# A change to a kernel

A Trainium2 kernel in Tile for eight cores. Each change is traced through the code before it is run; then its result is given, and at the end why.

## The inputs

From the reference program:

~~~python
kernel_name = 'mk_conv_seq_d2_conv_nchw192_8c7def'
~~~

The reference program's inputs, by name, type and shape, before any split over the cores:

~~~text
x: bfloat16 [16, 192, 56, 56]
L0_conv_norm1_g: bfloat16 [192]
L0_conv_norm1_b: bfloat16 [192]
L0_conv_qkv_w: bfloat16 [192, 576]
L0_conv_qkv_b: bfloat16 [576]
L0_conv_proj_w: bfloat16 [192, 192]
L0_conv_proj_b: bfloat16 [192]
L0_conv_rel_bias: bfloat16 [169, 6]
L0_conv_norm2_g: bfloat16 [192]
L0_conv_norm2_b: bfloat16 [192]
L0_conv_fc1_w: bfloat16 [192, 768]
L0_conv_fc1_b: bfloat16 [768]
L0_conv_fc2_w: bfloat16 [768, 192]
L0_conv_fc2_b: bfloat16 [192]
L1_conv_w1: bfloat16 [48, 192]
L1_conv_gamma: bfloat16 [48]
L1_conv_beta: bfloat16 [48]
L1_conv_running_mean: bfloat16 [48]
L1_conv_running_var: bfloat16 [48]
L1_conv_w2: bfloat16 [1728, 48]
L1_conv_b2: bfloat16 [1728]
L1_conv_bias: bfloat16 [192]
~~~

## The kernel

This version passes the check below.

~~~python
from contextlib import ExitStack
import ml_dtypes
import numpy as np
from concourse import bass, mybir
from concourse.libnrt import (
    PhysicalAddress,
    get_dma_mask_from_physical,
    logical_to_physical_core_id,
)
F32 = mybir.dt.float32
BF16 = mybir.dt.bfloat16
AF = mybir.ActivationFunctionType
ALU = mybir.AluOpType
AX = mybir.AxisListType
C = 192
NT = 392
HW = 3136
NEG = -1.0e30
NSS = 8
XB = 4
SBUF0 = 6
SCALE = 32 ** -0.5
PAY = 3 + 84
LO, HI, FULL = slice(0, 64), slice(64, 128), slice(0, 128)
HALF = (LO, HI)
def input_shard_spec():
    return {}
def dap(t, offset, dims):
    return bass.AP(tensor=t.tensor if isinstance(t, bass.AP) else t, offset=offset, ap=[list(d) for d in dims])
def masks():
    out = np.zeros((128, 2, 8, 49), np.float32)
    last = np.array([0, 0, 0, 0, 1, 1, 1])
    row = np.repeat(last, 7)
    col = np.tile(last, 7)
    for half in range(2):
        q = slice(64 * half, 64 * half + 49)
        out[q, 0, 7] = np.where(col[:, None] != col[None, :], NEG, 0.0)
        for w in range(8):
            out[q, 1, w] = np.where(row[:, None] != row[None, :], NEG, 0.0)
    return out[:, :, [0, 4, 1, 5, 2, 6, 3, 7]]
class Body:
    def __init__(self, tc, ins, outs):
        self.tc = tc
        self.nc = tc.nc
        self.ins = ins
        self.outs = outs
        self.st = {}
    def setup(self, ctx):
        tc, nc, ins = self.tc, self.nc, self.ins
        ent = ctx.enter_context
        self.wp = wp = ent(tc.sbuf_pool(name="wp", bufs=1))
        self.psG = ent(tc.psum_pool(name="psG", bufs=4))
        self.psS = ent(tc.psum_pool(name="psS", bufs=4))
        self.xp = ent(tc.sbuf_pool(name="xp", bufs=XB))
        self.r4 = ent(tc.sbuf_pool(name="r4", bufs=4))
        self.wk = ent(tc.sbuf_pool(name="wk", bufs=2))
        self.w1p = ent(tc.sbuf_pool(name="w1p", bufs=2))
        self.ownp = ent(tc.sbuf_pool(name="ownp", bufs=2))
        sctx = ExitStack()
        sp = sctx.enter_context(tc.sbuf_pool(name="setup", bufs=1))
        cst = np.zeros((128, 512), np.float32)
        cst[:, 0:128] = np.eye(128)
        cst[0:64, 128:192] = 1.0
        cst[64:128, 192:256] = 1.0
        cst[:49, 256:305] = np.eye(49)[::-1]
        cst[0, 320:322] = 1.0
        flg = np.zeros((8, 128), np.float32)
        flg[7] = 1.0
        cstd = nc.inline_tensor(cst.astype(ml_dtypes.bfloat16))
        flgd = nc.inline_tensor(flg)
        mskd = nc.inline_tensor(masks().reshape(128, -1))
        def row(tile_ap, key, eng):
            eng.dma_start(out=tile_ap, in_=dap(ins[key], 0, [[192, 1], [64, 3], [0, 2], [1, 64]]))
        vnames = ("L0_conv_norm1_b", "L0_conv_norm2_g", "L0_conv_norm2_b", "L0_conv_proj_b", "L0_conv_fc2_b", "L1_conv_bias")
        va = sp.tile([1, 3, 2, 64], BF16, name="va")
        vt = sp.tile([6, 3, 2, 64], BF16, name="vt")
        csb = wp.tile([128, 512], BF16, name="csb")
        wq = sp.tile([128, 3, 576], BF16, name="wq")
        wf1 = sp.tile([128, 3, 768], BF16, name="wf1")
        wsrc = lambda key, cols: dap(ins[key], 0, [[cols, 64], [64 * cols, 3], [1, cols]])
        row(va[:], "L0_conv_norm1_g", nc.sync)
        nc.scalar.dma_start(out=csb[:], in_=cstd[:, :])
        nc.sync.dma_start(out=wq[LO], in_=wsrc("L0_conv_qkv_w", 576))
        nc.scalar.dma_start(out=wq[HI], in_=wsrc("L0_conv_qkv_w", 576))
        for i, k in enumerate(vnames):
            row(vt[i : i + 1], k, nc.gpsimd)
        self.pid = nc.sync.partition_id()
        self.load(0)
        qbr = sp.tile([1, 576], BF16, name="qbr")
        nc.scalar.dma_start(out=qbr[:], in_=dap(ins["L0_conv_qkv_b"], 0, [[576, 1], [1, 576]]))
        tk = sp.tile([49, 7, 7, 6], BF16, name="tk")
        for r in range(7):
            nc.gpsimd.dma_start(
                out=tk[7 * r : 7 * r + 7].rearrange("p a b h -> p a (b h)"),
                in_=dap(ins["L0_conv_rel_bias"], 78 * r, [[6, 7], [78, 7], [1, 42]]),
            )
        self.load(1)
        self.flag = wp.tile([128, 1], F32, name="flag")
        nc.sync.dma_start(out=self.flag[:], in_=flgd[bass.ds(self.pid, 1), :].rearrange("o p -> p o"))
        msk = sp.tile([128, 2, 8, 49], F32, name="msk")
        nc.sync.dma_start(out=msk[:].rearrange("p v w k -> p (v w k)"), in_=mskd[:, :])
        self.wpj = wp.tile([96, 2, 192], BF16, name="wpj")
        nc.sync.dma_start(out=self.wpj[:], in_=dap(ins["L0_conv_proj_w"], 0, [[192, 96], [96 * 192, 2], [1, 192]]))
        self.load(2)
        for h in range(2):
            nc.sync.dma_start(out=wf1[HALF[h]], in_=wsrc("L0_conv_fc1_w", 768))
        f1r = sp.tile([1, 768], BF16, name="f1r")
        nc.sync.dma_start(out=f1r[:], in_=dap(ins["L0_conv_fc1_b"], 0, [[768, 1], [1, 768]]))
        self.wf2 = wp.tile([128, 6, 192], BF16, name="wf2")
        nc.sync.dma_start(out=self.wf2[:], in_=dap(ins["L0_conv_fc2_w"], 0, [[192, 128], [128 * 192, 6], [1, 192]]))
        w1b = sp.tile([48, 192], BF16, name="w1b")
        nc.sync.dma_start(out=w1b[:], in_=ins["L1_conv_w1"][:, :])
        w2b = sp.tile([128, 3, 4, 48], BF16, name="w2b")
        b2t = sp.tile([128, 3, 4], BF16, name="b2t")
        for h in range(2):
            nc.sync.dma_start(
                out=w2b[64 * h : 64 * h + 64].rearrange("p c t r -> p c (t r)"),
                in_=dap(ins["L1_conv_w2"], 0, [[432, 64], [432 * 64, 3], [1, 192]]),
            )
            nc.sync.dma_start(out=b2t[64 * h : 64 * h + 64], in_=dap(ins["L1_conv_b2"], 0, [[9, 64], [576, 3], [1, 4]]))
        bnr = sp.tile([4, 48], BF16, name="bnr")
        for i, k in enumerate(("gamma", "beta", "running_mean", "running_var")):
            nc.sync.dma_start(out=bnr[i : i + 1], in_=dap(ins["L1_conv_" + k], 0, [[48, 1], [1, 48]]))
        for t in range(3, min(XB, NSS)):
            self.load(t)
        self.csb = csb
        self.ident = csb[:, 0:128]
        self.ones = csb[:, 128:256]
        J = csb[0:49, 256:305]
        one1 = csb[0:1, 320:321]
        self.eps = wp.tile([128, 1], F32, name="eps")
        nc.vector.memset(self.eps[:], 1e-5)
        self.qt = [wp.tile([128, 8, 64], BF16, name=f"qt{i}") for i in range(6)]
        self.y1 = [wp.tile([128, 4, 3, 2, 64], BF16, name=f"y1_{i}") for i in range(2)]
        self.P = [wp.tile([128, 3, 4, 128], BF16, name=f"P_{i}") for i in range(2)]
        self.cv = [wp.tile([128, 3, 9, 57], BF16, name=f"cv{i}") for i in range(3)]
        self.pl2 = [wp.tile([128, 3, 2], F32, name=f"pl2_{i}") for i in range(2)]
        self.t4 = [wp.tile([49, 2, 2], BF16, name=f"t4_{i}") for i in range(2)]
        for t in self.y1:
            nc.gpsimd.memset(t[:].rearrange("p w c a k -> p (w c a) k")[:, :, 49:64], 0.0)
        for t in self.qt:
            nc.vector.memset(t[:, :, 49:64], 0.0)
        va_ps = self.psG.tile([128, 1024], BF16, name="psG")
        for ch in range(3):
            nc.tensor.transpose(va_ps[:, 2 * ch : 2 * ch + 1], va[:, ch].rearrange("p a b -> p (a b)"), one1)
        g1 = wp.tile([128, 3, 1], F32, name="g1")
        nc.vector.tensor_copy(g1[:], va_ps[:, 0:6].rearrange("p (c v) -> p c v", c=3)[:, :, 0:1])
        def fold(w, g, cols, name):
            gw = wp.tile([128, 3, cols], BF16, name="gw" + name)
            n = cols // 2
            for ch in range(3):
                nc.vector.tensor_scalar(gw[:, ch], w[:, ch], g(ch), None, ALU.mult)
            for h in range(2):
                m = self.bG()
                for ch in range(3):
                    nc.tensor.matmul(m[:, 0:n], self.ones, gw[:, ch, h * n : h * n + n], start=ch == 0, stop=ch == 2)
                for ch in range(3):
                    nc.vector.scalar_tensor_tensor(
                        gw[:, ch, h * n : h * n + n], m[:, 0:n], -1.0 / C, gw[:, ch, h * n : h * n + n], ALU.mult, ALU.add
                    )
            return gw
        with tc.high_priority():
            self.A0(0, nc.vector)
        self.wqk = fold(wq, lambda ch: g1[:, ch], 576, "q")
        def bmm(out, w, c0, n, vi, row):
            for ch in range(3):
                nc.tensor.matmul(out, w[0:64, ch, c0 : c0 + n], vecb[0:64, ch, vi : vi + 1], start=ch == 0, stop=False)
            nc.tensor.matmul(out, row[0:1, c0 : c0 + n], one1, start=False, stop=True)
        vps = self.psG.tile([128, 1024], BF16, name="psG")
        for ch in range(3):
            nc.tensor.transpose(vps[:, 8 * ch : 8 * ch + 6], vt[:, ch].rearrange("p a b -> p (a b)"), csb[0:6, 0:6])
        vv = vps[:, 0:24].rearrange("p (c v) -> p c v", c=3)[:, :, 0:6]
        vecb = wp.tile([128, 3, 6], BF16, name="vecb")
        vecf = wp.tile([128, 3, 6], F32, name="vecf")
        nc.vector.tensor_copy(vecb[:], vv)
        nc.vector.tensor_copy(vecf[:], vv)
        self.f2b = vecf[:, :, 4]
        self.cb = vecf[:, :, 5]
        self.qkb = wp.tile([128, 4], F32, name="qkb")
        vbp = wp.tile([96, 2], BF16, name="vbp")
        def biases():
            bps = self.bG()
            cols = lambda t, c, n, p: bmm(bps[p : p + n, t : t + 1], wq, c, n, 0, qbr)
            for t, c in ((0, 0), (1, 192)):
                cols(t, c, 128, 0)
            for t, c in ((2, 128), (3, 320)):
                for p in (0, 64):
                    cols(t, c, 64, p)
            for t, c in ((4, 384), (5, 480)):
                cols(t, c, 96, 0)
            qk = lambda v: v.rearrange("p (t c) -> p c t", c=2)
            nc.scalar.activation(qk(self.qkb[:])[:, 0], qk(bps[:, 0:4])[:, 0], AF.Copy, scale=SCALE)
            nc.scalar.copy(qk(self.qkb[:])[:, 1], qk(bps[:, 0:4])[:, 1])
            nc.scalar.copy(vbp[:], bps[0:96, 4:6])
        def tables():
            for t in self.P:
                nc.gpsimd.memset(t[:].rearrange("p h w (a k) -> p (h w a) k", a=2)[:, :, 49:64], 0.0)
            tps = self.bS()
            nc.vector.memset(tps[:, 0:147], 0.0)
            tkf = tk[:].rearrange("p a b h -> p (a b) h")
            for hp in range(3):
                for ab in range(2):
                    nc.tensor.matmul(
                        tps[64 * ab : 64 * ab + 49, hp * 49 : hp * 49 + 49], tkf[:, :, hp + 3 * ab], J, start=True, stop=True
                    )
            self.tab = wp.tile([128, 3, 8, 49], BF16, name="tab")
            mm = sp.tile([128, 1, 8, 49], F32, name="mm")
            nc.vector.scalar_tensor_tensor(
                mm[:].rearrange("p o w k -> p (o w k)"), msk[:, 1].rearrange("p w k -> p (w k)"), self.flag[:],
                msk[:, 0].rearrange("p w k -> p (w k)"), ALU.mult, ALU.add,
            )
            tv = tps[:, 0:147].rearrange("p (s o k) -> p s o k", o=1, k=49).broadcast_to([128, 3, 8, 49])
            nc.vector.tensor_tensor(self.tab[:], tv, mm[:].broadcast_to([128, 3, 8, 49]), ALU.add)
            pps = self.bG()
            self.pjb = wp.tile([128, 3], F32, name="pjb")
            for ch in range(3):
                for h in range(2):
                    for a in range(2):
                        nc.tensor.matmul(
                            pps[64 * h : 64 * h + 64, ch : ch + 1], self.wpj[:, a, ch * 64 : ch * 64 + 64],
                            vbp[:, a : a + 1], start=a == 0, stop=a == 1,
                        )
            nc.vector.tensor_tensor(self.pjb[:], pps[:, 0:3], vecf[:, :, 3], ALU.add)
        def rest():
            for t in self.cv:
                nc.gpsimd.memset(t[:, :, :, 0:1], 0.0)
            for t in self.pl2:
                nc.gpsimd.memset(t[:], 0.0)
            for t in self.t4:
                nc.gpsimd.memset(t[:, 0], 1.0)
                nc.gpsimd.memset(t[:, 1], 0.0)
            self.wf1p = fold(wf1, lambda ch: vecf[:, ch, 1:2], 768, "f")
            fps = self.bG()
            for m in range(6):
                bmm(fps[:, m : m + 1], wf1, 128 * m, 128, 2, f1r)
            self.f1bp = wp.tile([128, 6], F32, name="f1bp")
            nc.vector.tensor_copy(self.f1bp[:], fps[:, 0:6])
        def routing():
            w1d = sp.tile([48, 3, 2, 64], BF16, name="w1d")
            for h in range(2):
                nc.gpsimd.tensor_copy(w1d[:, :, h], w1b[:].rearrange("p (c f) -> p c f", c=3))
            w2c = sp.tile([128, 3, 4, 49], BF16, name="w2c")
            nc.gpsimd.tensor_copy(w2c[:, :, :, 0:48], w2b[:])
            nc.gpsimd.tensor_copy(w2c[:, :, :, 48], b2t[:])
            self.w1T = wp.tile([128, 3, 48], F32, name="w1T")
            t1 = self.psG.tile([128, 1024], BF16, name="psG")
            for ch in range(3):
                nc.tensor.transpose(
                    t1[:, ch * 48 : ch * 48 + 48], w1d[:, ch].rearrange("p a b -> p (a b)"), csb[0:48, 0:48]
                )
            nc.scalar.copy(self.w1T[:], t1[:, 0:144].rearrange("p (c r) -> p c r", c=3))
            self.w2T = wp.tile([49, 3, 4, 128], BF16, name="w2T")
            for ch in range(3):
                t2 = self.psG.tile([128, 1024], BF16, name="psG")
                for t in range(4):
                    nc.tensor.transpose(t2[0:49, t * 128 : t * 128 + 128], w2c[:, ch, t], self.ident)
                nc.scalar.copy(self.w2T[:, ch], t2[0:49, 0:512].rearrange("p (t c) -> p t c", t=4))
            bnt = self.psG.tile([128, 1024], BF16, name="psG")
            nc.tensor.transpose(bnt[0:48, 0:4], bnr[:], csb[0:4, 0:4])
            bn = wp.tile([48, 4], F32, name="bn")
            nc.scalar.copy(bn[:], bnt[0:48, 0:4])
            self.bnA = wp.tile([48, 1], F32, name="bnA")
            self.bnB = wp.tile([48, 1], F32, name="bnB")
            rs = wp.tile([48, 1], F32, name="bnrs")
            nc.scalar.activation(rs[:], bn[:, 3:4], AF.Ln, bias=self.eps[0:48])
            nc.scalar.activation(rs[:], rs[:], AF.Exp, scale=-0.5)
            nc.vector.tensor_tensor(rs[:], rs[:], bn[:, 0:1], ALU.mult)
            nc.vector.scalar_tensor_tensor(self.bnB[:], bn[:, 2:3], -1.0, rs[:], ALU.mult, ALU.mult)
            nc.vector.tensor_tensor(self.bnB[:], self.bnB[:], bn[:, 1:2], ALU.add)
            nc.vector.tensor_scalar(self.bnA[:], rs[:], 1.0 / HW, None, ALU.mult)
            self.pidp = nc.gpsimd.partition_id()
            self.pidv = nc.vector.partition_id()
            sctx.close()
        return biases, tables, rest, routing
    def bG(self):
        return self.psG.tile([128, 512], F32, name="psG")
    def warm(self, n):
        b = self.bG()
        for _ in range(n):
            self.nc.tensor.matmul(b[:], self.ident, self.csb[:], start=True, stop=True)
    def bS(self):
        return self.psS.tile([128, 512], F32, name="psS")
    def load(self, t):
        nc = self.nc
        x = self.xp.tile([128, 3, 7, 56], BF16, name="x")
        xd = self.ins["x"]
        r0 = self.pid * 7 + 3
        r1 = ((self.pid + 1) % 8) * 7
        for h in range(2):
            for d0, n, r in ((0, 4, r0), (4, 3, r1)):
                src = xd[2 * t + h, :, bass.ds(r, n), :].rearrange("(c p) r w -> p c (r w)", p=64)
                nc.sync.dma_start(out=x[64 * h : 64 * h + 64, :, d0 : d0 + n].rearrange("p c r w -> p c (r w)"), in_=src)
        self.st[t] = {"x": x}
    def sums(self, xw, eng, xeng=None, act=False):
        sq = self.wk.tile([128, 8, 3, 49], BF16, name="sq")
        xs = self.wk.tile([128, 8, 49], BF16, name="xs")
        ss = self.wk.tile([128, 8, 49], BF16, name="ss")
        xeng = xeng or eng
        xeng.tensor_tensor(xs[:], xw[:, :, 0], xw[:, :, 1], ALU.add)
        xeng.tensor_tensor(xs[:], xs[:], xw[:, :, 2], ALU.add)
        if act:
            self.nc.scalar.activation(sq[:], xw[:], AF.Square)
        else:
            eng.tensor_tensor(sq[:], xw[:], xw[:], ALU.mult)
        eng.tensor_tensor(ss[:], sq[:, :, 0], sq[:, :, 1], ALU.add)
        eng.tensor_tensor(ss[:], ss[:], sq[:, :, 2], ALU.add)
        return xs, ss
    def var(self, xs, ss):
        nc = self.nc
        m2 = self.wk.tile([128, NT], F32, name="m2")
        pm, pq = self.bG(), self.bG()
        nc.tensor.matmul(pm[:, 0:NT], self.ones, xs[:].rearrange("p w k -> p (w k)"), start=True, stop=True)
        nc.scalar.activation(m2[:], pm[:, 0:NT], AF.Square, scale=1.0 / C)
        nc.tensor.matmul(pq[:, 0:NT], self.ones, ss[:].rearrange("p w k -> p (w k)"), start=True, stop=True)
        nc.vector.scalar_tensor_tensor(m2[:], pq[:, 0:NT], 1.0 / C, m2[:], ALU.mult, ALU.subtract)
        nc.vector.tensor_scalar(m2[:], m2[:], 0.0, 1e-5, ALU.max, ALU.add)
        return m2
    def rstd(self, m2):
        nc = self.nc
        nc.scalar.activation(m2[:], m2[:], AF.Ln)
        r = self.wk.tile([128, 8, 1, 49], BF16, name="rstd")
        nc.scalar.activation(r[:].rearrange("p w o k -> p (w o k)"), m2[:], AF.Exp, scale=-0.5)
        return r
    def norm(self, xw, m2, y):
        r = self.rstd(m2)
        self.nc.vector.tensor_tensor(y, xw[:], r[:].broadcast_to([128, 8, 3, 49]), ALU.mult)
    def A0(self, t, eng):
        nc = self.nc
        d = self.st[t]
        x = d.pop("x")
        xw = self.r4.tile([128, 8, 3, 49], BF16, name="xw")
        xr = x[:].rearrange("p c r w -> p (c r) w")
        wr = xw[:].rearrange("p w c (r k) -> p w (c r) k", r=7)
        eng.tensor_copy(wr[:, 0:7], xr[:, :, 3:52].rearrange("p a (w k) -> p w a k", w=7))
        eng.tensor_copy(wr[:, 7, :, 0:4], xr[:, :, 52:56])
        eng.tensor_copy(wr[:, 7, :, 4:7], xr[:, :, 0:3])
        d["xw"] = xw
        d["s1"] = self.sums(xw, eng)
    def A0m(self, t):
        self.st[t]["m1"] = self.var(*self.st[t].pop("s1"))
    def A1r(self, t):
        self.st[t]["r1"] = self.rstd(self.st[t].pop("m1"))
    def A1y(self, t):
        d = self.st[t]
        y, r = self.y1[t % 2], d.pop("r1")
        for AB in range(2):
            w = slice(4 * AB, 4 * AB + 4)
            self.nc.vector.tensor_tensor(y[:, :, :, AB, 0:49], d["xw"][:, w], r[:, w].broadcast_to([128, 4, 3, 49]), ALU.mult)
    def A1(self, t, vev=None):
        nc = self.nc
        d = self.st[t]
        y = self.y1[t % 2]
        yv = y[:].rearrange("p w c a k -> p a w c k")
        q = [self.qt[3 * (t % 2) + i] for i in range(3)]
        k = [self.wk.tile([128, NT], BF16, name=f"k{i}") for i in range(3)]
        for T in range(2):
            b = [self.bG(), self.bG()]
            for ch in range(3):
                for s in range(2):
                    nc.tensor.matmul(
                        b[s][:, 0:NT], self.wqk[HALF[s], ch, 192 * T : 192 * T + 128], yv[HALF[s], :, :, ch, 0:49],
                        start=ch == 0, stop=ch == 2,
                    )
            if T == 0:
                for s in range(2):
                    nc.scalar.activation(
                        q[s][:, :, 0:49], b[s][:, 0:NT].rearrange("p (w k) -> p w k", w=8), AF.Identity, bias=self.qkb[:, 0:1],
                        scale=SCALE,
                    )
            yield
        for s in range(2):
            nc.scalar.activation(k[s][:], b[s][:, 0:NT], AF.Identity, bias=self.qkb[:, 1:2])
        b = [self.bG(), self.bG()]
        for ch in range(3):
            for s in range(2):
                for T in range(2):
                    o = 64 * (s ^ T)
                    nc.tensor.matmul(
                        b[T][o : o + 64, 0:NT], self.wqk[HALF[s], ch, 192 * T + 128 : 192 * T + 192], yv[HALF[s], :, :, ch, 0:49],
                        start=ch == 0, stop=ch == 2,
                    )
        yield
        nc.scalar.activation(
            q[2][:, :, 0:49], b[0][:, 0:NT].rearrange("p (w k) -> p w k", w=8), AF.Identity, bias=self.qkb[:, 2:3], scale=SCALE
        )
        for s in range(2):
            nc.scalar.activation(k[2][HALF[s]], b[1][HALF[1 - s], 0:NT], AF.Identity, bias=self.qkb[HALF[s], 3:4])
        V = [self.wk.tile([128, 4, 192], BF16, name=f"v{s}") for s in range(2)]
        d.update(q=q, k=k, V=V)
        for g in range(2):
            b = [self.bG(), self.bG()]
            for p2 in range(2):
                for ch in range(3):
                    for s in range(2):
                        rows = y[HALF[s], 2 * g + p2, ch].rearrange("p a k -> p (a k)")
                        nc.tensor.matmul(
                            b[s][:, 192 * p2 : 192 * p2 + 192], rows, self.wqk[HALF[s], ch, 384:576], start=ch == 0, stop=ch == 2
                        )
            for s in range(2):
                (vev or nc.scalar.copy)(
                    V[s][:, 2 * g : 2 * g + 2], b[s][:, 0:384].rearrange("p (w d) -> p w d", w=2)
                )
            yield
    def A2(self, t, s, norm_eng=None, ev=None):
        nc = self.nc
        d = self.st[t]
        vt = d["V"][s]
        P = self.P[s]
        banks = [self.bS() for _ in range(3)]
        for hp in range(3):
            nc.tensor.matmul(
                banks[hp][:, 0:NT], self.ident, self.tab[:, hp].rearrange("p w k -> p (w k)"), start=True, stop=True
            )
        for hp in range(3):
            for p in range(4):
                for AB in range(2):
                    w = p + 4 * AB
                    c = (2 * p + AB) * 49
                    for ab in range(2):
                        h = hp + 3 * ab
                        i, r = (s, 32 * h) if h < 4 else (2, 64 * s + 32 * (h - 4))
                        nc.tensor.matmul(
                            banks[hp][64 * ab : 64 * ab + 64, c : c + 49], d["q"][i][r : r + 32, w, :],
                            d["k"][i][r : r + 32, 49 * w : 49 * w + 49], start=False, stop=True, skip_group_check=True,
                        )
        yield
        for hp in range(3):
            sb = banks[hp]
            mx = self.wk.tile([128, 8, 1], BF16, name=f"mx{hp}")
            sv = sb[:, 0:NT].rearrange("p (w k) -> p w k", w=8)
            nc.vector.tensor_reduce(mx[:, :, 0], sv, AX.X, ALU.max, negate=True)
            nc.tensor.matmul(
                sb[:, 0:NT], self.ident, mx[:].broadcast_to([128, 8, 49]), start=False, stop=True, skip_group_check=True
            )
            nc.scalar.activation(P[:, hp].rearrange("p w (a k) -> p (w a) k", a=2)[:, :, 0:49], sv, AF.Exp)
        yield
        Pv = P[:].rearrange("p h w (a k) -> p (h w a) k", a=2)[:, :, 0:49]
        den = self.wk.tile([128, 24], F32, name="den")
        rec = self.wk.tile([128, 24, 1], F32, name="rec")
        nc.vector.tensor_reduce(den[:], Pv, AX.X, ALU.add)
        nc.vector.reciprocal(rec[:, :, 0], den[:])
        (norm_eng or nc.gpsimd).tensor_tensor(Pv, Pv, rec[:].broadcast_to([128, 24, 49]), ALU.mult)
        yield
        PT = self.wk.tile([128, 12, 2, 64], BF16, name="PT")
        for g in range(2):
            b = self.psS.tile([128, 1024], BF16, name="psS")
            for i in range(6):
                u = 6 * g + i
                nc.tensor.transpose(b[:, 128 * i : 128 * i + 128], P[:, u // 4, u % 4, :], self.ident)
            src = b[:, 0:768].rearrange("p (u a q) -> p u a q", u=6, a=2)
            (ev or nc.vector.tensor_copy)(PT[:, 6 * g : 6 * g + 6, :, 0:49], src[:, :, :, 0:49])
        yield
        oT = self.wk.tile([96, 2, 8, 49], BF16, name=f"oT{s}")
        o = [self.bS(), self.bS()]
        for hp in range(3):
            for p in range(4):
                for ab in range(2):
                    for AB in range(2):
                        rr = slice(64 * AB, 64 * AB + 49)
                        c = ab * 196 + p * 49
                        nc.tensor.matmul(
                            o[AB][32 * hp : 32 * hp + 32, c : c + 49], vt[rr, p, 96 * ab + 32 * hp : 96 * ab + 32 * hp + 32],
                            PT[rr, hp * 4 + p, ab, 0:49], start=True, stop=True,
                        )
        for AB in range(2):
            (ev or nc.vector.tensor_copy)(
                oT[:, :, 4 * AB : 4 * AB + 4].rearrange("p a w q -> p a (w q)"), o[AB][0:96, 0:NT].rearrange("p (a x) -> p a x", a=2)
            )
        d[f"oT{s}"] = oT
    def A3(self, t, xeng=None):
        nc = self.nc
        d = self.st[t]
        xw = d.pop("xw")
        x1 = self.r4.tile([128, 8, 3, 49], BF16, name="x1")
        for ch in range(3):
            b = self.bS() if ch < 2 else self.bG()
            for a in range(2):
                for s in range(2):
                    nc.tensor.matmul(
                        b[64 * s : 64 * s + 64, 0:NT], self.wpj[:, a, ch * 64 : ch * 64 + 64], d[f"oT{s}"][:, a].rearrange("p w q -> p (w q)"),
                        start=a == 0, stop=a == 1,
                    )
            nc.vector.scalar_tensor_tensor(
                x1[:, :, ch], b[:, 0:NT].rearrange("p (w k) -> p w k", w=8), self.pjb[:, ch : ch + 1], xw[:, :, ch],
                ALU.add, ALU.add,
            )
            yield
        d["x1"] = x1
        s = self.sums(x1, nc.vector, xeng, xeng is not None)
        yield
        d["m2"] = self.var(*s)
    def B(self, t):
        nc = self.nc
        d = self.st[t]
        x1 = d["x1"]
        yv = self.wk.tile([128, 8, 3, 49], BF16, name="y2")
        self.norm(x1, d.pop("m2"), yv[:])
        yield
        h = [self.w1p.tile([128, 6, NT], BF16, name=f"h{s}") for s in range(2)]
        d["h"] = h
        for m in range(6):
            b = [self.bG(), self.bG()]
            for ch in range(3):
                for s in range(2):
                    nc.tensor.matmul(
                        b[s][:, 0:NT], self.wf1p[HALF[s], ch, 128 * m : 128 * m + 128], yv[HALF[s], :, ch],
                        start=ch == 0, stop=ch == 2,
                    )
            for s in range(2):
                nc.scalar.activation(h[s][:, m], b[s][:, 0:NT], AF.Gelu, bias=self.f1bp[:, m : m + 1])
            yield
    def B2(self, t):
        nc = self.nc
        d = self.st[t]
        h, x1 = d.pop("h"), d.pop("x1")
        x2 = self.wk.tile([128, 8, 3, 49], BF16, name="x2")
        mine = self.wk.tile([128, PAY], F32, name="mine")
        sums = mine[:, 0:3]
        for ch in range(3):
            b = self.bS()
            for m in range(6):
                for s in range(2):
                    nc.tensor.matmul(
                        b[64 * s : 64 * s + 64, 0:NT], self.wf2[:, m, ch * 64 : ch * 64 + 64], h[s][:, m],
                        start=m == 0, stop=m == 5,
                    )
            nc.vector.scalar_tensor_tensor(
                x2[:, :, ch], b[:, 0:NT].rearrange("p (w k) -> p w k", w=8), self.f2b[:, ch : ch + 1], x1[:, :, ch],
                ALU.add, ALU.add, accum_out=sums[:, ch : ch + 1],
            )
            yield
        self.payload(t, x2, mine)
    def BF(self, t):
        nc = self.nc
        d = self.st[t]
        x1 = d.pop("x1")
        yv = self.wk.tile([128, 8, 3, 49], BF16, name="y2")
        self.norm(x1, d.pop("m2"), yv[:])
        yield
        h = [self.w1p.tile([128, 6, NT], BF16, name=f"h{s}") for s in range(2)]
        x2 = self.wk.tile([128, 8, 3, 49], BF16, name="x2")
        mine = self.wk.tile([128, PAY], F32, name="mine")
        acc = None
        def fc2(*ms):
            for ch, m in ((ch, m) for ch in range(3) for m in ms):
                for s in range(2):
                    nc.tensor.matmul(
                        acc[ch][64 * s : 64 * s + 64, 0:NT], self.wf2[:, m, ch * 64 : ch * 64 + 64], h[s][:, m],
                        start=m == 0, stop=m == 5,
                    )
        for m in range(6):
            b = [self.bG(), self.bG()]
            for ch in range(3):
                for s in range(2):
                    nc.tensor.matmul(
                        b[s][:, 0:NT], self.wf1p[HALF[s], ch, 128 * m : 128 * m + 128], yv[HALF[s], :, ch],
                        start=ch == 0, stop=ch == 2,
                    )
            for s in range(2):
                nc.scalar.activation(h[s][:, m], b[s][:, 0:NT], AF.Gelu, bias=self.f1bp[:, m : m + 1])
            if acc is None:
                acc = [self.bS() for _ in range(3)]
            if m > 1:
                fc2(m - 2)
            yield
        fc2(4, 5)
        for ch in range(3):
            nc.vector.scalar_tensor_tensor(
                x2[:, :, ch], acc[ch][:, 0:NT].rearrange("p (w k) -> p w k", w=8), self.f2b[:, ch : ch + 1], x1[:, :, ch],
                ALU.add, ALU.add, accum_out=mine[:, ch : ch + 1],
            )
        self.payload(t, x2, mine)
    def payload(self, t, x2, mine):
        nc = self.nc
        d = self.st[t]
        cv = self.cv[t % 3]
        x2r = x2[:].rearrange("p w c (r k) -> p c r w k", r=7)
        pay = mine[:, 3:PAY].bitcast(BF16).rearrange("p (c w) -> p c w", c=3)
        nc.vector.tensor_copy(pay[:, :, 3:52].rearrange("p c (w k) -> p c w k", w=7), x2r[:, :, 6, 0:7])
        nc.vector.tensor_copy(pay[:, :, 52:56], x2r[:, :, 6, 7, 0:4])
        nc.vector.tensor_copy(pay[:, :, 0:3], x2r[:, :, 6, 7, 4:7])
        cc = self.cc
        cc.remote_dma_broadcast_einops(self.every[t][:], mine[:], remote_sem=cc.sems[t], repeat="R p f -> S p R f")
        cc.wait_inc(cc.sems[t], 16, acquire=[self.every[t][:]])
        for ch in range(3):
            nc.gpsimd.tensor_copy(cv[:, ch, 1:8, 4:53].rearrange("p r (w k) -> p r w k", w=7), x2r[:, ch, :, 0:7])
        nc.gpsimd.tensor_copy(cv[:, :, 1:8, 53:57], x2r[:, :, :, 7, 0:4])
        nc.gpsimd.tensor_copy(cv[:, :, 1:8, 1:4], x2r[:, :, :, 7, 4:7])
        d["cv"] = cv
    def Cw(self, t, by, last=False, pool_sum=False):
        nc = self.nc
        d = self.st[t]
        ev = self.every[t]
        cv = d["cv"]
        gn = self.wk.tile([128, 3, 58], BF16, name="gn")
        nflat = cv[:].rearrange("p c r w -> p c (r w)")
        eng, pid = (nc.vector, self.pidv) if last else (nc.gpsimd, self.pidp)
        eng.tensor_scalar(gn[:], nflat[:, :, 4 * 57 : 4 * 57 + 58], self.flag[:], -1.0, ALU.mult, ALU.mult)
        prev = (pid + 7) % 8
        eng.tensor_copy(cv[:, :, 0, 1:57], ev[:].bitcast(BF16)[:, bass.ds(prev, 1), 6 : 2 * PAY].rearrange("p o (c w) -> p (o c) w", c=3))
        pl2 = self.pl2[t % 2]
        if pool_sum:
            s4 = self.wk.tile([128, 4, 3], F32, name="s4")
            nc.gpsimd.tensor_tensor(s4[:], ev[:, 0:4, 0:3], ev[:, 4:8, 0:3], ALU.add)
            nc.gpsimd.tensor_tensor(s4[:, 0:2], s4[:, 0:2], s4[:, 2:4], ALU.add)
            for h in range(2):
                nc.gpsimd.tensor_tensor(pl2[HALF[h], :, h], s4[HALF[h], 0], s4[HALF[h], 1], ALU.add)
        else:
            sums = ev[:, :, 0:3].rearrange("p r f -> p f r")
            for h in range(2):
                nc.vector.tensor_reduce(pl2[HALF[h], :, h], sums[HALF[h]], AX.X, ALU.add)
        yield
        tp = self.bG()
        for ch in range(3):
            nc.tensor.matmul(tp[0:48, 0:2], self.w1T[:, ch], pl2[:, ch], start=ch == 0, stop=ch == 2)
        tt = self.wk.tile([48, 2], F32, name="tt")
        t4 = self.t4[t % 2]
        nc.vector.tensor_scalar(tt[:], tp[0:48, 0:2], self.bnA[:], self.bnB[:], ALU.mult, ALU.add)
        nc.vector.tensor_scalar(t4[0:48, 0], tt[:], 0.0, None, ALU.max)
        nc.vector.scalar_tensor_tensor(t4[0:48, 1], tt[:], 0.0, t4[0:48, 0], ALU.max, ALU.subtract)
        yield
        wps = self.bG()
        for u in range(12):
            nc.tensor.matmul(
                wps[:, 4 * u : 4 * u + 4], self.w2T[:, u // 4, u % 4], t4[:].rearrange("p k h -> p (k h)"), start=True, stop=True
            )
        wt = self.wk.tile([128, 12], F32, name="wt")
        w3 = wps[:, 0:48].rearrange("p (u k h) -> p u h k", k=2, h=2)
        for h in range(2):
            nc.vector.tensor_reduce(wt[HALF[h]], w3[HALF[h], :, h], AX.X, ALU.add)
        yield
        dg = self.wk.tile([128, 12, 128], BF16, name="dg")
        for k in range(6) if last else (0, 1, 2, 3, 8, 9, 10, 11) if by == "dve" else () if by == "act" else range(4):
            nc.vector.tensor_scalar(dg[:, k], self.ident, wt[:, k : k + 1], None, ALU.mult)
        for k in (6, 7, 8, 9, 10, 11) if last else (8, 9, 10, 11, 0, 1, 2, 3) if by == "act" else ():
            nc.scalar.activation(dg[:, k], self.ident, AF.Copy, scale=wt[:, k : k + 1])
        for k in () if last else (4, 8) if by == "pool" else (4,):
            nc.gpsimd.tensor_tensor(
                dg[:, k : k + 4], self.ident.rearrange("p (o c) -> p o c", o=1).broadcast_to([128, 4, 128]),
                wt[:, k : k + 4].rearrange("p (u o) -> p u o", o=1).broadcast_to([128, 4, 128]), ALU.mult,
            )
        d["dg"], d["gn"] = dg, gn
    def Cc(self, t, act=(), order=(0, 1, 2)):
        nc = self.nc
        d = self.st.pop(t)
        cv, dg, gn = d["cv"], d["dg"], d["gn"]
        if t < SBUF0:
            self.own[t] = self.ownp.tile([128, 3, NT], BF16, name="own")[:]
        else:
            self.own[t] = self.recv[t][0][:, :, 168:560]
        out = self.own[t]
        for ch in order:
            b = self.bG()
            flat = cv[:, ch].rearrange("p r c -> p (r c)")
            for k in range(4):
                dr, dc = (-1, k - 1) if k < 3 else (0, -1)
                st = (1 + dr) * 57 + 1 + dc
                rhs = flat[:, st : st + 399].rearrange("p (r c) -> p r c", c=57)[:, :, 0:56]
                nc.tensor.matmul(b[:, 0:NT], dg[:, 4 * ch + k], rhs, start=k == 0, stop=False)
            for k in range(3):
                nc.tensor.matmul(b[:, 224:280], dg[:, 4 * ch + k], gn[:, ch, k : k + 56], start=False, stop=k == 2)
            if ch in act:
                nc.scalar.activation(out[:, ch], b[:, 0:NT], AF.Identity, bias=self.cb[:, ch : ch + 1])
            else:
                nc.vector.tensor_scalar(out[:, ch], b[:, 0:NT], self.cb[:, ch : ch + 1], None, ALU.add)
            yield
    def send(self, *items):
        nc, tc, cc = self.nc, self.tc, self.cc
        pieces = []
        for t, sems in items:
            buf, at = self.recv[t]
            own = self.own[t]
            for c, sem in sems.items() if isinstance(sems, dict) else enumerate(sems):
                if t < SBUF0:
                    cs = slice(c * NT, c * NT + NT) if len(sems) > 1 else slice(0, 3 * NT)
                    src = own.rearrange("p c k -> p (c k)")[:, cs]
                    to = lambda r, at=at, cs=cs: [(at(r - 1)[:, cs], slice(None))]
                    acq = buf[:, :, cs]
                else:
                    c, sl = c if isinstance(c, tuple) else (c, FULL)
                    src, acq = own[sl, c], buf[sl, c]
                    to = lambda r, b=buf[sl, c]: (
                        [(b[:, 168 + NT * r : 168 + NT * r + NT], slice(None))]
                        if r < 7
                        else [(b[:, 168 + NT * 7 :], slice(0, 224)), (b[:, 0:168], slice(224, NT))]
                    )
                pieces.append((src, to, acq, cc.sems[sem]))
        for arm in tc.SwitchCoreId([mybir.EngineType.Pool], n=256):
            rank = arm.logical % 8
            if rank == 0:
                masks = []
                for r in range(1, 8):
                    src = logical_to_physical_core_id(arm.logical + r, arm.node_id_4)
                    masks.append(bin(get_dma_mask_from_physical(src, arm.pa.phys)).count("1"))
                for _, to, acq, sem in pieces:
                    cc.wait_inc(sem, sum(m * len(to(r + 1)) for r, m in enumerate(masks)), acquire=[acq])
            else:
                dst = logical_to_physical_core_id(arm.logical - rank, arm.node_id_4)
                pa = PhysicalAddress.from_phys(dst, node_id=arm.node_id_4)
                for src, to, _, sem in pieces:
                    for d, cs in to(rank):
                        cc.remote_dma(
                            d, src[:, cs], remote_sem=sem,
                            pid=pa.pnc, routing_id=pa.rid, dma_engine_mask=get_dma_mask_from_physical(arm.pa.phys, dst),
                        )
        for t, sems in items:
            buf, at = self.recv[t]
            puts = []
            for h in range(2):
                base = (2 * t + h) * C * HW
                sl = HALF[h]
                if t >= SBUF0:
                    for c in range(3):
                        puts.append((c, buf[sl, c], base + c * 64 * HW, [[HW, 64], [1, HW]]))
                    continue
                for c in range(3):
                    mid = buf[0:6, sl, c * NT : c * NT + NT].rearrange("r p f -> p r f")
                    puts.append((c, mid, base + c * 64 * HW + 560, [[HW, 64], [NT, 6], [1, NT]]))
                last = at(6)[sl].rearrange("p (c k) -> p c k", c=3)
                for src, row in ((last[:, :, 0:224], 52), (last[:, :, 224:], 0), (self.own[t][sl], 3)):
                    puts.append((3, src, base + row * 56, [[HW, 64], [64 * HW, 3], [1, src.shape[2]]]))
            if len(sems) > 1:
                first = [c[0] if isinstance(c, tuple) else c for c in sems] if isinstance(sems, dict) else [0, 1, 2, 3]
                puts.sort(key=lambda v: first.index(v[0]))
            for _, *a in puts:
                self.put(*a)
    def put(self, src, offset, dims):
        self.nc.sync.dma_start(out=dap(self.outs[0], offset, dims), in_=src, cond=self.pid == 0)
def run(*gens):
    live = [g for g in gens if g is not None]
    while live:
        for g in list(live):
            try:
                next(g)
            except StopIteration:
                live.remove(g)
def step(g):
    if g is not None:
        next(g, None)
def kernel(tc, ins, outs):
    nc = tc.nc
    with ExitStack() as ctx:
        bd = Body(tc, ins, outs)
        biases, tables, rest, routing = bd.setup(ctx)
        bd.own = [None] * NSS
        ctx.enter_context(tc.manual_schedule(engines={mybir.EngineType.Activation, mybir.EngineType.PE}))
        nc.scalar.preload_act_table_set("natural_log_exp_and_others")
        def go(*gens):
            for g in gens:
                step(g)
        def hi(*gens):
            with tc.high_priority():
                go(*gens)
        biases()
        bd.A0m(0)
        bd.warm(8)
        bd.A1r(0)
        with tc.high_priority():
            bd.A1y(0)
        bd.A0(1, nc.vector)
        a1 = bd.A1(0, nc.vector.tensor_copy)
        go(a1)
        tables()
        go(a1)
        bd.A0m(1)
        go(a1, a1)
        bd.A1r(1)
        go(a1, a1)
        with tc.high_priority():
            bd.A1y(1)
        bd.A0(2, nc.gpsimd)
        for t in range(XB, XB + 3):
            bd.load(t)
        a1, a3 = bd.A1(1), bd.A3(0)
        s0, s1 = (bd.A2(0, k, (nc.gpsimd, nc.vector)[k], nc.scalar.copy) for k in range(2))
        go(s0, a1, a1, s0, a1, s1)
        hi(s0)
        go(a1, s1, a1, a1)
        bd.A0m(2)
        hi(s1)
        bd.A1r(2)
        bd.A1y(2)
        hi(s0)
        rest()
        hi(s1, s0, s1)
        go(a3, a3, a3)
        bd.A0(3, nc.gpsimd)
        if 3 + XB < NSS:
            bd.load(3 + XB)
        live = lambda f, t, *a: f(t, *a) if 0 <= t < NSS else None
        w = None
        for i in range(2, NSS):
            a1 = live(bd.A1, i)
            s0 = live(bd.A2, i - 1, 0)
            s1 = live(bd.A2, i - 1, 1, nc.vector if i == 2 else None)
            a3p, a3 = a3, live(bd.A3, i - 1, nc.gpsimd if i == NSS - 1 else None)
            b = live(bd.B, i - 2)
            b2 = live(bd.B2, i - 3)
            wp, w = w, live(bd.Cw, i - 3, "dve" if i == NSS - 1 else "pool")
            c = live(bd.Cc, i - 4, (0, 1, 2))
            if i >= 1:
                nc.scalar.preload_act_table_set("natural_log_exp_and_others")
            if i == 2:
                order = (a3p, a1, a1, s0, a3p, a1, s0, s1, s0, a1, s1, b, a1)
            else:
                order = (a1, a1, s0, wp, a1, s0, wp, a3p, wp, s0, s1, a1, a1, a3p, s1)
            for g in order:
                step(g)
            if i + 1 < NSS:
                with tc.high_priority():
                    bd.A0m(i + 1)
            step(s1)
            if i == 3:
                hi(b)
            elif i > 3:
                step(b)
            step(c)
            if i == 2:
                routing()
            if i + 1 < NSS:
                bd.A1r(i + 1)
            for g in (s0 if i == 2 else None, c, c, c, b2, b2, a1):
                step(g)
            if i + 1 < NSS:
                bd.A1y(i + 1)
            if i == 3:
                hi(b, b)
            else:
                go(b, b)
            for g in (b2, b2, s0, s1, b, b):
                step(g)
            with tc.high_priority():
                step(w)
            for g in (s0, s1):
                step(g)
            if i + 2 < NSS:
                bd.A0(i + 2, nc.gpsimd)
                if i + 2 + XB < NSS:
                    bd.load(i + 2 + XB)
            for g in (b, b):
                step(g)
            if i >= 4:
                bd.send((i - 4, [8 + i - 4]))
            for g in (a3, a3, a3):
                step(g)
            if i == 2:
                late = ctx.enter_context(tc.sbuf_pool(name="late", bufs=1))
                bd.every = [late.tile([128, 8, PAY], F32, name=f"every{t}") for t in range(NSS)]
                bd.recv = []
                for t in range(NSS):
                    if t < SBUF0:
                        rb = nc.dram_tensor(f"recv{t}", [7, 128, 3 * NT], BF16)
                        bd.recv.append((rb[:, :, :], lambda r, b=rb: b[r]))
                    else:
                        rb = late.tile([128, 3, HW], BF16, name=f"recv{t}")
                        bd.recv.append((rb[:], None))
                bd.cc = ctx.enter_context(
                    tc.collective(
                        replica_groups=[list(range(8))], shared_outs=[*(e[:] for e in bd.every), *(q[0] for q in bd.recv)],
                        sems=8 + 4 + 13,
                    )
                )
            for g in (a1, s0, s1, a3p, b, b2, c, wp):
                if g is not None:
                    assert next(g, "end") == "end"
        T = NSS - 1
        preload = lambda: nc.scalar.preload_act_table_set("natural_log_exp_and_others")
        s0, s1 = bd.A2(T, 0, None, nc.scalar.copy), bd.A2(T, 1)
        a3p, a3 = a3, bd.A3(T)
        b, b2, b26, f = bd.B(T - 1), bd.B2(T - 2), bd.B2(T - 1), bd.BF(T)
        w4, w5, w6 = w, bd.Cw(T - 2, "pool", pool_sum=True), bd.Cw(T - 1, "act")
        c4, c5, c6 = bd.Cc(T - 3, (2,)), bd.Cc(T - 2), bd.Cc(T - 1, (0, 1, 2), (1, 2, 0))
        preload()
        go(s0, a3p, b2)
        hi(s0, w4)
        go(s1)
        hi(s0)
        go(b2)
        hi(w4, s1, s1)
        go(b2, a3p)
        hi(s0)
        go(b, b2, w4)
        hi(s0)
        go(c4, c4, b)
        hi(w5, s1)
        go(b)
        hi(s1)
        hi(w5, a3, a3, a3)
        go(c4, c4)
        bd.send((4, [12, 13, 14]))
        go(b)
        hi(w5)
        go(b)
        hi(a3)
        go(w5, b, c5, b)
        hi(a3)
        preload()
        hi(f)
        go(c5, c5, c5)
        bd.send((5, [15, 16, 17]))
        go(b26, b26, b26, b26)
        go(f, f, f, w6, f, f, w6, f, w6, w6)
        hi(f)
        run(c6)
        for _ in bd.Cw(T, "act", True):
            bd.warm(3)
        run(bd.Cc(T))
        bd.send((6, {1: 18, 2: 19, 0: 20}), (7, {0: 21, 1: 22, (2, LO): 23, (2, HI): 24}))
~~~

## The check

Each version is built for the chip and then run in the instruction-level simulator with its race detector on. The run must end, and the outputs must be finite and agree with the reference within bounds. A version can fail by a data race, a semaphore race, a deadlock, NaN or inf, wrong values, a read of memory that it has not written, or a refusal by the build. The simulator fills memory that was never written with NaN and refuses most reads of bytes that still belong to an earlier tile. Tile gives a tile its slot at its first write; tiles of one tag take their slots in the order in which the code first writes them, while other ready work may be reordered; a deadlock over slots is found when the kernel is built.

## Change 1, to the kernel above

~~~diff
--- before.py
+++ after.py
@@ -721,6 +721,7 @@
                     puts.append((3, src, base + row * 56, [[HW, 64], [64 * HW, 3], [1, src.shape[2]]]))
             if len(sems) > 1:
                 first = [c[0] if isinstance(c, tuple) else c for c in sems] if isinstance(sems, dict) else [0, 1, 2, 3]
+                puts = [v for v in puts if v[0] in first]
                 puts.sort(key=lambda v: first.index(v[0]))
             for _, *a in puts:
                 self.put(*a)
@@ -869,7 +870,7 @@
         a3p, a3 = a3, bd.A3(T)
         b, b2, b26, f = bd.B(T - 1), bd.B2(T - 2), bd.B2(T - 1), bd.BF(T)
         w4, w5, w6 = w, bd.Cw(T - 2, "pool", pool_sum=True), bd.Cw(T - 1, "act")
-        c4, c5, c6 = bd.Cc(T - 3, (2,)), bd.Cc(T - 2), bd.Cc(T - 1, (0, 1, 2), (1, 2, 0))
+        c4, c5, c6 = bd.Cc(T - 3, (2,)), bd.Cc(T - 2), bd.Cc(T - 1, (0, 2), (1, 2, 0))
         preload()
         go(s0, a3p, b2)
         hi(s0, w4)
@@ -899,10 +900,11 @@
         go(c5, c5, c5)
         bd.send((5, [15, 16, 17]))
         go(b26, b26, b26, b26)
-        go(f, f, f, w6, f, f, w6, f, w6, w6)
+        go(f, f, f, w6, f, w6, f, w6, f, w6, c6)
+        bd.send((6, {1: 18}))
         hi(f)
         run(c6)
         for _ in bd.Cw(T, "act", True):
             bd.warm(3)
         run(bd.Cc(T))
-        bd.send((6, {1: 18, 2: 19, 0: 20}), (7, {0: 21, 1: 22, (2, LO): 23, (2, HI): 24}))
+        bd.send((6, {2: 19, 0: 20}), (7, {0: 21, 1: 22, (2, LO): 23, (2, HI): 24}))
~~~

### Trace

1. Hunks in order.
 - `send`: adds `puts = [v for v in puts if v[0] in first]` under `if len(sems) > 1:`. It touches the list of output DMAs.
 - `c6`: its `act` goes from (0, 1, 2) to (0, 2), so channel 1 is evacuated by VectorE.
 - `go(f, ...)`: the steps of `f` and `w6` are interleaved differently, and one `c6` step is added (psG, psS).
 - New `bd.send((6, {1: 18}))` before `hi(f)`: semaphore 18, `recv[6]` channel 1.
 - The last send drops `1: 18` for item 6.

2. Generator counts. `BF` yields once after the norm and once in each of six m trips. `hi(f)` takes the norm yield. The old line had 3+2+1 = 6 steps of f, and the new one has 3+1+1+1 = 6. The final `hi(f)` then runs `fc2(4, 5)` and the payload in both versions. `Cw` has three yields, and its fourth step sets `d["dg"], d["gn"] = dg, gn`. The new line has four `w6` steps before `c6`, so dg exists when `Cc` does `self.st.pop(t)`. This closes.

3. The `c6` step. Order is (1, 2, 0), so the first step does ch = 1: `b = self.bG()`, four matmuls, three correction matmuls, then `nc.vector.tensor_scalar(out[:, ch], b[:, 0:NT], self.cb[:, ch : ch + 1], None, ALU.add)`. VectorE may read PSUM and write BF16 to SBUF. `out` is `self.recv[6][0][:, :, 168:560]`, 392 columns. Only `recv[6][:, 1, 168:560]` is written locally so far.

4. PSUM pressure. Are psG slots held across the moved steps? In each m trip `b` is read by the two Gelus before the yield; `tp` and `wps` in `Cw` are evacuated inside their own step; `acc` uses three of the four psS slots, and nothing moved takes psS. The `c6` bank is evacuated before its yield. No slot cycle appears.

5. Semaphore pairing. The first send uses 18 once, the last uses 19, 20 and 21 to 24. On core 0 `wait_inc(sem, ...)` is made once per semaphore, and each sender addresses each one once. For c = 1, rank r < 7 gives one DMA and rank 7 two, counted by `len(to(r + 1))`. Can the earlier receive on core 0 hold up the others? Channel 1 of t = 6 needs only `every[6]`, whose broadcast was issued in the last `b26` step, before this send. `payload(7)` is not needed. No cycle.

6. The puts of the first send. `items` is ((6, {1: 18}),). With t = 6 >= SBUF0 the loop is:
 - `for c in range(3): puts.append((c, buf[sl, c], base + c * 64 * HW, ...))`
 Two halves give six puts, c = 0, 1, 2, 0, 1, 2. Is the list cut to channel 1? The filter stands under `if len(sems) > 1:`, and `len({1: 18})` is 1. The filter is skipped, so all six go to `self.put`.

7. Who wrote the bytes these puts read? For c = 0 the source is `recv[6][0:64, 0, 0:3136]`. The local columns 168:560 of channel 0 come from `run(c6)`, which is later in the code. Remote columns are admitted by `wait_inc` on semaphore 20, only in the last send. The sole acquire before these puts is `buf[FULL, 1]`. Nothing earlier writes channels 0 and 2 of `recv[6]`: it is a bufs=1 tile of `late`, and no memset touches it. So core 0, where `cond=self.pid == 0` holds, reads unwritten bytes with its very first put.

8. Could those reads be delayed until the data is in? Tile tracks dependencies in program order; the later `Cc` writes to channels 0 and 2 are writes after these reads and wait for them. The local block is therefore certainly unwritten at the read. The remote ranks' DMAs into channels 0 and 2 are also unordered against these early reads, a possible race met later.

9. The last send. `{2: 19, 0: 20}` has length 2, so `first` = [2, 0] and the filter drops channel 1, which was already put. Item 7 has `first` = [0, 1, 2, 2], which keeps all channels. Channels 0 and 2 of t = 6 are put again with complete data, so the final output could be overwritten correctly. That does not remove the earlier read. For t = 5 `sems` is the list [15, 16, 17] and `first` is [0, 1, 2, 3], so nothing is lost; single-semaphore sends skip the branch.

10. Weighing. Certain on every schedule: the first send's puts for channels 0 and 2 read `recv[6]` bytes that nothing has written. Second, and possible: a race between those reads and the remote writes. NaN could be copied to the output for a while, but the read itself comes first. The forecast is a failure by reading memory that was never written.

Verdict before the run: it reads memory that it has not written, or goes out of bounds (chance of passing: 4 in 100).

### Result

The version read memory that it had not written, or went out of bounds.

~~~text
concourse.bass_interp.WorkerFailure: Worker process crashed during simulation: 1 (exit code 1)
Worker 1 raised RuntimeError: Attempt to read data for sbuf tensor recv6_1488 (id: 156) accessed memory that's uninitialized
~~~

## Trying a fix

Steps 6 and 7 found this fault: the uninitialized `recv6_1488` is `recv[6]`, whose channels 0 and 2 are put early because `{1: 18}` skips `if len(sems) > 1:`. The branch must also admit a one-entry dict, so that the added filter leaves only channel 1.

~~~diff
--- before.py
+++ after.py
@@ -720,5 +720,5 @@
                 for src, row in ((last[:, :, 0:224], 52), (last[:, :, 224:], 0), (self.own[t][sl], 3)):
                     puts.append((3, src, base + row * 56, [[HW, 64], [64 * HW, 3], [1, src.shape[2]]]))
-            if len(sems) > 1:
+            if len(sems) > 1 or isinstance(sems, dict):
                 first = [c[0] if isinstance(c, tuple) else c for c in sems] if isinstance(sems, dict) else [0, 1, 2, 3]
                 puts = [v for v in puts if v[0] in first]
~~~

The early send now puts two channel-1 halves, and both wait for semaphore 18 and the local block from the first `c6` step. The last send puts channels 2 and 0, so the six puts of item 6 are each made once. List arguments behave as before. The remaining risk is the earlier Pool switch and the new interleaving of `w6` and `c6`, where a hidden ordering fault could show; the counts of 4 `w6` and 6 `f` steps close. Chance of passing: 88 in 100.

The patched version passed the check.

The run confirms that the filter now also serves the one-entry dict and that the early channel 1 send passes; the patched version was not run on a chip. The patch cures the fault and gives up no part of the change. The new `c6` step and the reordered `w6` steps passed only together with the rest. The filter could instead stand before the guard, with `first` computed there.

## Why change 1 failed

The deciding rule is the checker's: no read of unwritten memory. Before the change, one send carried all three channels of item 6, after `run(c6)` and with every acquire.

On a chip (not run) the premature puts would store stale bytes. The last send puts channels 0 and 2 again to the same addresses with finished data, and Tile tracks write-after-write, so the final output is likely right. The objection is then the checker's, apart from wasted DMA traffic.

The trace in hindsight. The forecast was right. Steps 6 and 7 decided it. Step 5 has a slip: "each sender addresses each one once" fails for rank 7, which issues two DMAs per piece, as the same step then counts. Its total is unaffected. Step 7 places the read on core 0; the message says Worker 1, and no printed line maps workers to cores, so that placement stays an inference from `cond`. The step counts hold: six `f` and four `w6` steps in the new line. The pass of the patched version closes, for the simulator, the doubts about slots, pairing and the moved `c6` step. The race that step 8 called possible, early reads against remote writes, was not reported by any run; its reads are absent from the patched version, since channels 0 and 2 are no longer read early.

To carry over. When a send is split by channel, evaluate the guard around the output filter for a one-entry dictionary, and check that every put it leaves reads only channels already written locally and acquired.
